# A change to a kernel

A Trainium2 kernel in raw Bass. Each change is traced through the code before it is run; then its result is given, and at the end why.

## The inputs

From the reference program:

~~~python
kernel_name = 'mk_lm_tower_d2_tok_ids768_r4_53eee7'
~~~

The reference program's inputs, by name, type and shape:

~~~text
x: int32 [16, 128]
mask_BS_i1_0: int32 [16, 128]
L0_tok_tok_table: float32 [30522, 192]
L0_tok_seg_table: float32 [2, 192]
L0_tok_pos_table: float32 [128, 192]
L0_tok_gamma: float32 [192]
L0_tok_beta: float32 [192]
L0_attn_w_norm1: float32 [192]
L0_attn_W_in: float32 [384, 192]
L0_attn_W_gate: float32 [384, 192]
L0_attn_W_xproj: float32 [128, 384]
L0_attn_W_dt: float32 [384, 96]
L0_attn_b_dt: float32 [384]
L0_attn_A_log: float32 [384, 16]
L0_attn_D_skip: float32 [384]
L0_attn_W_out: float32 [192, 384]
L0_attn_w_ffn_norm: float32 [192]
L0_attn_W_up: float32 [512, 192]
L0_attn_W_gate_ffn: float32 [512, 192]
L0_attn_W_down: float32 [192, 512]
L0_ffn_W1: float32 [8, 768, 192]
L0_ffn_b1: float32 [8, 768]
L0_ffn_W2: float32 [8, 192, 768]
L0_ffn_b2: float32 [8, 192]
L0_ffn_Wr1: float32 [192, 192]
L0_ffn_br1: float32 [192]
L0_ffn_Wr2: float32 [8, 192]
L0_ffn_br2: float32 [8]
L1_attn_c_attn_w: float32 [192, 576]
L1_attn_c_attn_b: float32 [576]
L1_attn_c_proj_w: float32 [192, 192]
L1_attn_c_proj_b: float32 [192]
L1_ffn_gate_w: float32 [16, 192]
L1_ffn_w1: float32 [16, 512, 192]
L1_ffn_w2: float32 [16, 192, 512]
L1_ffn_w3: float32 [16, 512, 192]
L1_ffn_sw1: float32 [1024, 192]
L1_ffn_sw2: float32 [192, 1024]
L1_ffn_sw3: float32 [1024, 192]
~~~

## The kernel

This version passes the check below. Parts that the changes do not touch are left out, as marked.

~~~python
import itertools
from contextlib import ExitStack
import concourse.bass as bass
from concourse import mybir
F32 = mybir.dt.float32
I32 = mybir.dt.int32
BF16 = mybir.dt.bfloat16
ACT = mybir.ActivationFunctionType
ALU = mybir.AluOpType
AXX = mybir.AxisListType.X
ds = bass.ds
P = 128
B = 16
D = 192
KH = 96
CT = 4
NCH = B // CT
CN = CT * P
NST = 16
DG = 3
FF0 = 4
E0, E1 = 8, 16
# ... lines 23 to 28 left out
def blocks_needed(experts):
    n = 2 * B * P // P + experts - 1
    return n + n % 2
NB0, NB1 = blocks_needed(E0), blocks_needed(E1)
REG = (B + 1) * P
C_ID, C_TRI, C_ONE, C_CAUSAL = 0, 128, 256, 384
C_REV = 512
# ... lines 36 to 42 stand in the diff
V_N1, V_NF, V_BR1, V_BDT, V_DSK, V_BQK, V_ALOG, V_END = 0, 2, 4, 6, 9, 12, 18, 18 + DG * NST
def tower(nc, tok, seg, tok_tab, seg_tab, pos_tab, consts, rows, cols, w_pick, w_in, w_gate, w_x, w_dt, w_out,
          w_up, w_gf, w_down, w_r1, w_r2, w_qk, w_v, w_proj, w_g, w_s1, w_s3, w_s2, e0_in, e0_out, e1_in, e1_out,
          out):
    with ExitStack() as ctx:
        def sb(name, shape, dt=F32):
            return ctx.enter_context(nc.sbuf_tensor(name, shape, dt))
# ... lines 50 to 60 stand in the diff
        row = sb("row", [P, R_END])
        col = sb("col", [P, V_END])
        pos = sb("pos", [P, D])
        pick = sb("pick", [P, K_END])
        wreg = sb("wreg", [P, 7936])
        def carve(shapes):
# ... lines 67 to 80 left out
        wr2 = sb("wr2", [KH, 2, E0])
        wg = sb("wg", [KH, 2, E1])
        ew_in_all = [sb(f"ew_in{k}", [P, 2048]) for k in range(2)]
        ew_out = [sb(f"ew_out{k}", [P, EF0 * D + EF0 + D]) for k in range(2)]
        mr = sb("mr", [P, CT, D])
        nr = sb("nr", [P, CT, D])
        xT = sb("xT", [KH, 2, CN])
        xTF_all = sb("xTF", [P, 2 * CN])
        xTF = xTF_all[0:KH, :].rearrange("p (k t) -> p k t", k=2)
        xd = xTF_all[:, 0:CN]
        l_rms = sb("l_rms", [P, CT])
        n_rstd = sb("n_rstd", [P, CT])
        n_shift = sb("n_shift", [P, CT])
        x_rms = sb("x_rms", [P, B])
        st = sb("st", [P, 2 * CT, 6])
        mv = sb("mv", [P, 2 * CT, 2])
        vv, vh, yy, tt = [sb(n, [P, 2 * CT]) for n in ("vv", "vh", "yy", "tt")]
        ti = sb("ti", [P, 2 * CT], I32)
        arena = sb("arena", [P, 24576])
        def part(n, words, parts=P):
            return arena[0:parts, n:n + words]
        def wide(n):
            return part(n * 1536, 1536).rearrange("p (g t) -> p g t", g=DG)
        zT, dtT, uT = [wide(0), wide(1)], wide(2), [wide(4), wide(5)]
        upT = [part(4608 + CN * n, CN) for n in range(2)]
        tA, yT = wide(6), wide(7)
        dec = [part(12288 + 1024 * n, 1024) for n in range(3)]
        hid = [part(15360 + 1024 * n, 1024) for n in range(3)]
        raw = [part(18432, 1024), part(19456, 1024), ew_in_all[1][:, 0:1024]]
        hc = [ew_in_all[0][:, 0:1024], ew_in_all[0][:, 1024:2048], ew_out[0][:, 0:1024], ew_out[1][:, 0:1024]]
        actT0 = part(20480, FF0 * CN).rearrange("p (f t) -> p f t", f=FF0)
# ... lines 112 to 119 stand in the diff
        sm = [part(n, H * P).rearrange("p (b a k) -> p b a k", b=4, a=3) for n in (10240, 13824)]
        pT = [part(n, H * P).rearrange("p (h q) -> p h q", h=H) for n in (11776, 15360)]
        xTS = xTF
        rden = part(13312, H)
        smax = part(13328, H)
        actT1 = part(17920, SF * CN).rearrange("p (f t) -> p f t", f=SF)
        EW = 11264
        e_in = [[w[0:KH, :] for w in ew_in_all] + [part(EW + step * x, n, KH) for x in range(2)]
                for step, n in ((2886, 1536), (2816, 2048))]
# ... lines 129 to 135 stand in the diff
        sc1 = sb("sc1", [P, B, E1])
        sc0 = sc1[:, :, 0:E0]
        hot_all = [sb(f"hot{r}", [P, B * E1]) for r in range(2)]
        row_f = sb("row_f", [P, 2, B])
        row_i = sb("row_i", [P, 2, B], I32)
# ... lines 141 to 151 stand in the diff
            return part(9216 + 256 * n, words)
        def tiles_by(words, t0, nt, ne):
            return words[:, t0 * ne:(t0 + nt) * ne].rearrange("p (t e) -> p t e", e=ne)
        ident = cst[:, C_ID:C_ID + P]
        bproj_b = row[:, R_BP:R_BP + D].rearrange("p (a d) -> p a d", a=1).broadcast_to((P, CT, D))
        s_idx, s_sm, s_wa, s_wb = sem("s_idx"), sem("s_sm"), sem("s_wa"), sem("s_wb")
        s_emb = [sem(f"s_emb{c}") for c in range(3)]
        s_ready, s_neg = sem("s_ready"), sem("s_neg")
# ... lines 160 to 165 left out
        s_raw, s_dtw = [sem(f"s_raw{k}") for k in range(3)], [sem(f"s_dtw{g}") for g in range(DG)]
# ... lines 167 to 171 left out
        s_mask, s_rank, s_row, s_dl, s_ex, s_zid, s_pos, s_gw, s_zero = [[sem(f"{n}{m}") for m in range(2)] for n in
                                                                    ("s_mask", "s_rank", "s_row", "s_dl", "s_ex", "s_zid", "s_pos", "s_gw", "s_zero")]
        s_scat = [sem(f"s_scat{m}") for m in range(2)]
# ... lines 175 to 180 left out
        s_bt, s_bx, s_bh, s_ba, s_by, s_yb = [[sem(f"{n}{m}") for m in range(2)] for n in ("s_bt", "s_bx", "s_bh", "s_ba", "s_by", "s_yb")]
        s_bg = sem("s_bg")
        s_ybf = [sem(f"s_ybf{k}") for k in range(2)]
        s_yo = [[sem(f"s_yo_{m}{k}") for k in range(2)] for m in range(2)]
        s_g = [sem(f"s_g{m}") for m in range(2)]
        t_xn, t_xnT, t_xT, t_qk, t_qkT, t_v, t_vr = [sem(n) for n in ("t_xn", "t_xnT", "t_xT", "t_qk", "t_qkT", "t_v", "t_vr")]
# ... lines 187 to 192 stand in the diff
        U_BANK, Y_BANK, W_BANKS = (0, 2), 6, (7, 5, 4)
        def place(k):
            c, n = divmod(k, PAIRS)
            g, m = divmod(n, PAIRS // DG)
            return c, g, m // 2, m % 2
        enter_at = {0: [("eturn", 0), ("eturn", 1)], 1: [("egate", 0)], 2: [("egate", 1)], 3: [("egate", 2)], 6: [("ez", 0)],
# ... lines 199 to 233 left out
        HT, HN = CT // 2, CN // 2
# ... lines 235 to 240 left out
        def _(sp):
            sp.dma_start(tok_i[:, :], tok).then_inc(s_idx, 16)
            sp.dma_start(seg_i[:, :], seg).then_inc(s_idx, 16)
            small = [(pos[:, :], pos_tab), (row[:, :], rows.broadcast_to((P, R_END))), (col[:, :], cols), (cst[:, :], consts)]
# ... lines 245 to 249 left out
            for dst, src in small:
                sp.dma_start(dst, src).then_inc(s_sm, 16)
            for dst, src in first:
                sp.dma_start(dst, src).then_inc(s_wa, 16)
            def expert_loads(m, ne, nb, t_in, t_out, n_in, n_out):
                sp.wait_ge(s_zid[m], 1)
                sp.dma_start(sorted_rows[m][ne * REG:ne * REG + P, :], zero[:, :]).then_inc(s_zero[m], 16)
                with sp.Fori(0, ne // 2) as e:
                    at = [sp.value_load(zid[0:1, ds(e * 2 + k, 1)], min_val=0, max_val=ne * REG - P) for k in range(2)]
                    for r in at:
                        sp.dma_start(sorted_rows[m][ds(r, P), :], zero[:, :]).then_inc(s_zero[m], 16)
                sp.wait_ge(s_pos[m], 1)
                with sp.Fori(0, nb // 4) as i:
                    for j in range(4):
                        e = sp.value_load(eid[0:1, ds(i * 4 + j, 1)], min_val=0, max_val=ne - 1)
                        sp.wait_ge(s_w1f[j], i + QUADS[m] + 1)
                        sp.nop(nofuse=True)
                        sp.dma_start(e_in[m][j][:, 0:n_in], t_in[ds(e, 1), :, :].rearrange("a p n -> (a p) n"))\
                          .then_inc(s_w1[j], 16)
                        sp.wait_ge(s_w2f[j], i + QUADS[m] + 1)
                        sp.nop(nofuse=True)
                        sp.dma_start(e_out[m][j][:, 0:n_out], t_out[ds(e, 1), :, :].rearrange("a p n -> (a p) n"))\
                          .then_inc(s_w2[j], 16)
            def store_dt(c, g):
                sp.wait_ge(s_dt, DG * c + g + 1)
                for r in range(4):
                    sp.dma_start(dt_rows[c][4 * g:4 * g + 4, r // 2, :, (r % 2) * CN:(r % 2 + 1) * CN],
                                 dtT[32 * r:32 * r + 32, g, :]).then_inc(s_dtw[g], 16)
            def spread_dt(k):
                c, g, i, half = place(k)
                if k % 8 == 0:
                    sp.wait_ge(s_dtw[g], 64 * (c + 1))
                if k >= 3:
                    sp.wait_ge(s_dec, 2 * (k - 2))
                sp.dma_start(raw[k % 3], dt_rows[c][4 * g + i, half:half + 1].broadcast_to((NST, 8, 2 * CN))).then_inc(s_raw[k % 3], 16)
            for g in range(DG):
                store_dt(0, g)
            for k in range(NCH * PAIRS):
                c, n = divmod(k, PAIRS)
                if c + 1 < NCH and n in (21, 22, 23):
                    store_dt(c + 1, n - 21)
                spread_dt(k)
# ... lines 292 to 299 stand in the diff
                  .then_inc(s_out, 16)
            sp.wait_ge(s_out, NCH * 16)
        @block.gpsimd
        def _(pool):
            pool.wait_ge(s_idx, 32)
            def embed(c, tiles=range(CT)):
                for t in [c * CT + j for j in tiles]:
                    pool.indirect_dma_start(h_rows[:, t, :], None, tok_tab, bass.IndirectOffsetOnAxis(tok_i[:, t:t + 1], 0))\
                        .then_inc(s_emb[min(c, 2)], 16)
                    pool.indirect_dma_start(x_rows[:, t, :], None, seg_tab, bass.IndirectOffsetOnAxis(seg_i[:, t:t + 1], 0))\
                        .then_inc(s_emb[min(c, 2)], 16)
            def spread_row(ap, n):
                return ap.rearrange("p (a d) -> p a d", a=1).broadcast_to((P, n * CT, D))
            def embed_sum(c):
                h = h_rows[:, c * CT:(c + 1) * CT, :]
                pool.tensor_tensor(h, h, x_rows[:, c * CT:(c + 1) * CT, :], ALU.add)
                pool.drain()
            def embed_pos(c):
                h = h_rows[:, c * CT:(c + 1) * CT, :]
                pool.tensor_tensor(h, h, spread_row(pos[:, :], 1), ALU.add)
                pool.drain().then_inc(s_fsum, 1)
            def embed_gamma(c):
                h = h_rows[:, c * CT:(c + 1) * CT, :]
                pool.tensor_tensor(h, h, spread_row(row[:, R_GAM:R_GAM + D], 1), ALU.mult)
                pool.drain()
            def embed_beta(c):
                h = h_rows[:, c * CT:(c + 1) * CT, :]
                pool.tensor_tensor(h, h, spread_row(row[:, R_BET:R_BET + D], 1), ALU.add)
# ... lines 328 to 337 stand in the diff
                pool.tensor_tensor(dtT[:, g, :], dtT[:, g, :], tA[:, g, :], ALU.add)
                pool.drain().then_inc(s_dt, 1)
            def gate_z(c, g):
                pool.wait_ge(s_raws, DG * (c - 1) + g + 1)
                z = zT[c % 2][:, g, :]
                pool.tensor_tensor(z, z, tA[:, g, :], ALU.mult)
                pool.drain().then_inc(s_z, 1)
            def scale_z(c, g):
                pool.tensor_tensor(uT[c % 2][:, g, :], dtT[:, g, :], zT[c % 2][:, g, :], ALU.mult).then_inc(s_u, 1)
            def add_mamba(c, x):
                rows, mine = slice(c * CT + 2 * x, c * CT + 2 * x + 2), slice(2 * x, 2 * x + 2)
                pool.wait_ge(s_mr, 2 * c + x + 1)
                pool.tensor_tensor(h_rows[:, rows, :], h_rows[:, rows, :], mr[:, mine, :], ALU.add).then_inc(s_hm, 1)
            def leave_act(c, f):
                pool.wait_ge(s_up, FF0 * c + f + 1)
                pool.tensor_tensor(actT0[:, f, :], actT0[:, f, :], upT[f % 2], ALU.mult).then_inc(s_act, 1)
            def add_scores_bias(c):
                pool.wait_ge(s_sc0, c + 1)
                sc = sc0[:, c * CT:(c + 1) * CT, :]
                pool.tensor_tensor(sc, sc, row[:, R_BR2:R_BR2 + E0].rearrange("p (a e) -> p a e", a=1).broadcast_to((P, CT, E0)),
                                   ALU.add).then_inc(s_ch, 1)
            def weigh_hidden(k):
# ... lines 360 to 365 left out
                pool.tensor_tensor(hc[k % 4].rearrange("p (x t) -> p x t", x=2), hid[k % 3].rearrange("p (x t) -> p x t", x=2),
                                   Ct[c % 2].rearrange("p (a t) -> p a t", a=1).broadcast_to((P, 2, CN)), ALU.mult)\
# ... lines 368 to 371 left out
            pool.wait_ge(s_emb[0], 2 * CT * 16)
# ... lines 373 to 377 left out
            pool.wait_ge(s_emb[1], 2 * CT * 16)
# ... lines 379 to 388 left out
            for c in range(NCH):
                for n in range(PAIRS):
                    weigh_hidden(c * PAIRS + n)
                    if c == 0:
                        if n < CT:
                            embed(3, (n,))
                        if n == 5:
                            pool.wait_ge(s_emb[2], 4 * CT * 16)
# ... lines 397 to 430 left out
                        leave_act(c - 1, (14, 15, 20, 21).index(n))
                    if c == NCH - 1:
                        if n in (12, 14):
                            leave_act(c - 1, n - 12)
                            leave_act(c - 1, n - 11)
# ... lines 436 to 476 stand in the diff
            act.activation(neg_a, col[:, V_ALOG:V_END].rearrange("p (g s) -> p g s", g=DG), ACT.Exp).then_inc(s_neg, 1)
            act.wait_ge(s_ready, 1)
            def filled(*job):
                bank, n = seats[job]
                act.wait_ge(s_wfull[bank], n + 1)
                return bank
            def enter_scale(c):
                act.wait_ge(s_rms, c + 1)
                for j in range(CT):
                    t = c * CT + j
                    act.activation(nr[:, j, :], x_rows[:, t, :], ACT.Copy, scale=x_rms[:, t:t + 1])
# ... lines 488 to 545 left out
            def leave_down(c, x):
                b = filled("ldown", c, x)
                rows = slice(c * CT + 2 * x, c * CT + 2 * x + 2)
                act.activation(h_rows[:, rows, :], ps[:, b, 0:2 * D].rearrange("p (j d) -> p j d", j=2), ACT.Copy)\
                   .then_inc(s_wfree[b], 1)
                act.drain().then_inc(s_hx, 1)
            def leave_norm(c):
                act.wait_ge(s_ln, c + 1)
                for j in range(CT):
                    t = c * CT + j
                    act.activation(x_rows[:, t, :], h_rows[:, t, :], ACT.Identity, bias=n_shift[:, j:j + 1], scale=n_rstd[:, j:j + 1])
# ... lines 557 to 565 left out
            def leave_score(c, _):
                b = filled("lscore", c, 0)
                act.activation(sc0[:, c * CT:(c + 1) * CT, :], ps[:, b, 0:CT * E0].rearrange("p (j e) -> p j e", e=E0), ACT.Copy)\
                   .then_inc(s_wfree[b], 1)
                act.drain().then_inc(s_sc0, 1)
            def decay(k):
# ... lines 572 to 574 left out
                for x in range(2):
                    j = (g * 4 + i) * 4 + 2 * half + x
                    act.wait_ge(s_raw[k % 3], 16 * (k // 3 + 1))
                    o = dec[k % 3][:, x * CN:(x + 1) * CN].rearrange("p (b t) -> p b t", b=CT)
                    t = raw[k % 3][:, x * CN:(x + 1) * CN].rearrange("p (b t) -> p b t", b=CT)
# ... lines 580 to 638 left out
            def route_exp(m, ne):
                act.wait_ge(s_dl[m], 1)
                act.activation(rb(3, B), rb(2, B), ACT.Exp)
                if m:
                    act.activation(rb(5, B * ne), rb(4, B * ne), ACT.Exp)
                act.drain().then_inc(s_ex[m], 1)
            def load_row(m, ne, b, k, turn):
                act.wait_ge(s_xbf[k], turn)
                act.nop(nofuse=True)
                r = act.value_load(rid[0:1, b], min_val=0, max_val=ne * REG)
                act.dma_start(xb[k], sorted_rows[m][ds(r, P), :]).then_inc(s_xb[k], 16)
            def first_rows(m, ne):
                act.wait_ge(s_pos[m], 1)
                act.wait_ge(s_zero[m], (ne + 1) * 16)
                act.wait_ge(s_scat[m], 2 * B * 16)
                for k in range(2):
                    load_row(m, ne, slice(k, k + 1), k, HALVES[m] + 1)
            route_exp(0, E0)
            first_rows(0, E0)
            def relu_quad(i, more):
                for j in range(4):
                    k, w = j % 2, e_out[0][j]
                    if k == 0 and (more or j == 0):
                        for n in range(2):
                            load_row(0, E0, ds(i * 4 + j + 2 + n, 1), n, i * 2 + j // 2 + 2)
# ... lines 664 to 669 left out
            with act.Fori(0, NB0 // 4 - 1) as i:
                relu_quad(i, True)
            relu_quad(NB0 // 4 - 1, False)
# ... lines 673 to 700 left out
            with act.Fori(1, NCH) as i:
# ... lines 702 to 704 left out
            route_exp(1, E1)
            for f in range(3, SF):
                shared_silu(NCH - 1, f, last_banks)
            first_rows(1, E1)
            def silu_pair(i, more):
                if more:
                    for k in range(2):
                        load_row(1, E1, ds(i * 2 + 2 + k, 1), k, i + HALVES[1] + 2)
# ... lines 713 to 720 left out
        def _(pe):
# ... lines 722 to 861 left out
            pe.wait_ge(s_ready, 1)
# ... lines 863 to 938 left out
            def expert_blocks(m, nb, fg, gated):
                if m == 0:
                    for k in range(2):
                        pe.sem_inc(s_xbf[k], 1)
                    for j in range(4):
                        pe.sem_inc(s_w1f[j], 1)
                        pe.sem_inc(s_w2f[j], 1)
# ... lines 946 to 1000 left out
            def attention_chunk(i, first, final):
# ... lines 1002 to 1076 left out
                if final:
                    pe.wait_ge(t_act, (i - 1) * SF + SF)
                    route_ranks(1, E1, 1, (NCH - 1) * CT, 0)
# ... lines 1080 to 1084 left out
                for j in range(CT):
                    last = accumulate(ps[:, 6, j * E1:(j + 1) * E1], [(xTS[:, k, j * P:(j + 1) * P], wg[:, k, :]) for k in range(2)])
# ... lines 1087 to 1091 left out
            with pe.Fori(1, NCH - 1) as i:
# ... lines 1093 to 1100 left out
            route_ranks(1, E1, 2, CT, 6)
            route_totals(1, E1, 7)
# ... lines 1103 to 1109 left out
            expert_blocks(1, NB1, EF1, True)
        @block.vector
        def _(ve):
            def rstd(out, n, eps, rms):
                v, h, y, t = vv[:, 0:n], vh[:, 0:n], yy[:, 0:n], tt[:, 0:n]
                if rms:
                    ve.tensor_tensor(t, mv[:, 0:n, 0], mv[:, 0:n, 0], ALU.mult)
                    ve.drain()
                    ve.scalar_tensor_tensor(out=v, in0=t, scalar=eps, in1=mv[:, 0:n, 1], op0=ALU.add, op1=ALU.add)
                else:
                    ve.tensor_scalar(v, mv[:, 0:n, 1], eps, None, ALU.add)
                ve.drain()
                ve.tensor_scalar(ti[:, 0:n], v.bitcast(I32), 1, None, ALU.logical_shift_right)
                ve.tensor_scalar(h, v, -0.5, None, ALU.mult)
                ve.drain()
                ve.tensor_scalar(y.bitcast(I32), ti[:, 0:n], -1.0, float(0x5f3759df), ALU.mult, ALU.add)
                for step in range(3):
                    ve.drain()
                    ve.tensor_tensor(t, y, y, ALU.mult)
                    ve.drain()
                    ve.tensor_tensor(t, t, h, ALU.mult)
                    ve.drain()
                    ve.scalar_tensor_tensor(out=out if step == 2 else y, in0=t, scalar=1.5, in1=y, op0=ALU.add, op1=ALU.mult)
# ... lines 1133 to 1140 left out
            def norm(dst, src, eps, rms=False, n=CT):
                moments(src, n)
                rstd(yy[:, 0:n], n, eps, rms)
                for j in range(n):
                    if rms:
                        ve.tensor_scalar(dst[:, j, :], src[:, j, :], yy[:, j:j + 1], None, ALU.mult)
                    else:
                        ve.tensor_scalar(dst[:, j, :], src[:, j, :], mv[:, j, 0:1], yy[:, j:j + 1], ALU.subtract, ALU.mult)
# ... lines 1149 to 1152 left out
            ve.memset(zero[:, :], 0.0)
# ... lines 1154 to 1157 left out
            for g in range(DG):
                ve.tensor_scalar(diag_d[:, g, :], ident, col[:, V_DSK + g:V_DSK + g + 1], None, ALU.mult)
# ... lines 1160 to 1165 left out
            def embed_rows(c, n):
                ve.wait_ge(s_femb, c + n)
                x = x_rows[:, c * CT:(c + n) * CT, :]
# ... lines 1169 to 1171 left out
                ve.tensor_tensor(tt[:, 0:m], yy[:, 0:m], yy[:, 0:m], ALU.mult)
                ve.drain()
                ve.tensor_tensor(mv[:, 0:m, 1], tt[:, 0:m], mv[:, 0:m, 1], ALU.mult)
# ... lines 1175 to 1182 left out
            def leave_norm(c):
# ... lines 1184 to 1186 left out
                ve.scalar_tensor_tensor(out=n_shift[:, :], in0=mv[:, 0:CT, 0], scalar=-1.0, in1=n_rstd[:, :], op0=ALU.mult, op1=ALU.mult)
                ve.drain().then_inc(s_ln, 1)
            def route_picks(m, ne, t0, nt):
                sc = sc1[:, t0:t0 + nt, 0:ne]
                hot = [tiles_by(h[:, :], t0, nt, ne) for h in hot_all]
                tmp, rest, before = [tiles_by(rt(n), 0, nt, ne) for n in (0, 3, 2)]
                both = tiles_by(rt(1), 0, nt, ne)
                key = rt(4, nt)
                rev = cst[:, C_REV:C_REV + ne].rearrange("p (a e) -> p a e", a=1).broadcast_to((P, nt, ne))
                def per_tile(ap):
                    return ap.rearrange("p (t a) -> p t a", a=1).broadcast_to((P, nt, ne))
                for r, scores in ((0, sc), (1, rest)):
                    top = best[:, r, t0:t0 + nt]
                    ve.tensor_reduce(top, scores, AXX, ALU.max)
# ... lines 1201 to 1203 left out
                    ve.tensor_tensor(tmp, tmp, rev, ALU.mult)
                    ve.drain()
                    ve.tensor_reduce(key, tmp, AXX, ALU.max)
# ... lines 1207 to 1209 left out
                    if r == 0:
                        ve.scalar_tensor_tensor(out=rest, in0=hot[0], scalar=NEG, in1=sc, op0=ALU.mult, op1=ALU.add)
                        ve.drain()
                ve.tensor_tensor(both, hot[0], hot[1], ALU.add)
                ve.tensor_copy(before[:, 0, :], seen_all[:, 0:ne])
                ve.drain()
                for t in range(nt):
                    after = before[:, t + 1, :] if t + 1 < nt else seen_all[:, 0:ne]
                    ve.tensor_tensor(after, before[:, t, :], both[:, t, :], ALU.add)
                    ve.drain()
                ve.drain().then_inc(s_mask[m], 1)
            def route_places(m, ne, n, t0, nt, bank, seat_free=None):
                ve.wait_ge(s_rank[m], n)
                where = tiles_by(rt(0), 0, nt, ne)
                first = cst[:, C_REG:C_REG + ne].rearrange("p (a e) -> p a e", a=1).broadcast_to((P, nt, ne))
                ve.tensor_tensor(where, ps[:, bank, 0:nt * ne].rearrange("p (t e) -> p t e", e=ne), first, ALU.add)
# ... lines 1226 to 1229 left out
                for r in range(2):
                    ve.tensor_tensor(tiles_by(rt(3 + r), 0, nt, ne), where, tiles_by(hot_all[r][:, :], t0, nt, ne), ALU.mult)
                ve.drain()
                for r in range(2):
                    ve.tensor_reduce(row_f[:, r, t0:t0 + nt], tiles_by(rt(3 + r), 0, nt, ne), AXX, ALU.add)
                ve.drain()
                ve.tensor_copy(row_i[:, :, t0:t0 + nt], row_f[:, :, t0:t0 + nt])
# ... lines 1237 to 1243 stand in the diff
                ve.tensor_tensor(over, total.rearrange("p (e a) -> p e a", a=1).broadcast_to((P, ne, B)),
                                 cst[:, C_THR:C_THR + B].rearrange("p (a t) -> p a t", a=1).broadcast_to((P, ne, B)), ALU.is_gt)
                ve.tensor_tensor(zid[:, 0:ne], total[0:1, :], cst[0:1, C_REG:C_REG + ne], ALU.add)
                ve.drain().then_inc(s_zid[m], 1)
                ve.tensor_reduce(blocks, over, AXX, ALU.add)
                ve.drain()
                ve.tensor_tensor_scan(last, cst[:, C_ONE:C_ONE + ne], blocks, 0.0, ALU.mult, ALU.add)
                ve.drain()
                past, theirs = [arena[0:1, n:n + nb * ne].rearrange("p (b e) -> p b e", e=ne) for n in (15360, 16384)]
                num, done = [arena[0:1, n:n + nb] for n in (17408, 17472)]
                block = cst[0:1, C_BLK:C_BLK + nb]
                ve.tensor_tensor(past, last[0:1, :].rearrange("p (a e) -> p a e", a=1).broadcast_to((1, nb, ne)),
                                 block.rearrange("p (b a) -> p b a", a=1).broadcast_to((1, nb, ne)), ALU.is_le)
                ve.drain()
                ve.tensor_tensor(theirs, past, blocks[0:1, :].rearrange("p (a e) -> p a e", a=1).broadcast_to((1, nb, ne)), ALU.mult)
                ve.tensor_reduce(num, past, AXX, ALU.add)
                ve.drain()
                ve.tensor_reduce(done, theirs, AXX, ALU.add)
                ve.tensor_scalar(eid[:, 0:nb], num, float(ne - 1), None, ALU.min)
                ve.drain()
                ve.tensor_tensor(done, block, done, ALU.subtract)
                ve.tensor_scalar(num, num, float(REG), None, ALU.mult)
                ve.drain()
                ve.scalar_tensor_tensor(out=num, in0=done, scalar=float(P), in1=num, op0=ALU.mult, op1=ALU.add)
# ... lines 1268 to 1287 stand in the diff
                if m:
                    ve.tensor_tensor(tiles_by(rb(4), 0, B, ne), sc1[:, :, :],
                                     first.rearrange("p (t a) -> p t a", a=1).broadcast_to((P, B, ne)), ALU.subtract)
                ve.drain().then_inc(s_dl[m], 1)
                ve.wait_ge(s_ex[m], 1)
                if m:
                    ve.tensor_reduce(rb(6, B), tiles_by(rb(5), 0, B, ne), AXX, ALU.add)
                else:
                    ve.tensor_scalar(rb(6, B), rb(3, B), 1.0, None, ALU.add)
                ve.drain()
                ve.reciprocal(gate_w[:, 0, :], rb(6, B))
                ve.drain()
                ve.tensor_tensor(gate_w[:, 1, :], gate_w[:, 0, :], rb(3, B), ALU.mult)
                ve.drain().then_inc(s_gw[m], 1)
            def scan_pair(k):
# ... lines 1303 to 1307 left out
                ve.tensor_tensor(bx, bx, Bt[c % 2].rearrange("p (a t) -> p a t", a=1).broadcast_to((P, 2, CN)), ALU.mult)
# ... lines 1309 to 1312 left out
                ve.tensor_tensor_scan(hid[k % 3], dec[k % 3], bx.rearrange("p x t -> p (x t)"), 0.0, ALU.mult, ALU.add)\
# ... lines 1314 to 1317 left out
            ve.tensor_scalar(neg_a, neg_a, -1.0, None, ALU.mult)
            ve.drain().then_inc(s_ready, 1)
            for g in range(DG):
# ... lines 1321 to 1323 left out
                ve.tensor_tensor(zT[0][:, g, :], ps[:, bank, :], tA[:, g, :], ALU.mult).then_inc(s_wfree[bank], 1)
# ... lines 1325 to 1327 left out
            for k in range(NCH * PAIRS):
# ... lines 1329 to 1340 left out
                if c == NCH - 1:
                    if n == 10:
                        ve.wait_ge(s_ch, 2)
                        route_picks(0, E0, 0, 2 * CT)
                    if n == 13:
                        bank = seats["rank", c - 1, 1][0]
                        route_places(0, E0, 1, 0, 2 * CT, bank, s_wfree[bank])
# ... lines 1348 to 1351 left out
            def half_rows(x):
                ve.wait_ge(h_op, x + 1)
                rows, mine = half_tiles(x)
                ve.tensor_tensor(mr[:, mine, :], x_rows[:, rows, :], ps[:, 4 * x, 0:HT * D].rearrange("p (j d) -> p j d", j=HT), ALU.add)
# ... lines 1356 to 1358 left out
                ve.tensor_tensor(h_rows[:, rows, :], h_rows[:, rows, :], mr[:, mine, :], ALU.add)
            def half_xT(x):
                ve.wait_ge(h_hfT, x + 1)
                for k in range(2):
                    ve.tensor_scalar(xT[:, k, half_cols(x)], ps[0:KH, 4 * x + 1, k * HN:(k + 1) * HN],
                                     col[0:KH, V_NF + k:V_NF + k + 1], None, ALU.mult)
                ve.drain().then_inc(s_fT, 1)
            def half_act(x, f):
                ve.wait_ge(s_sl, (LAST + x) * FF0 + f + 1)
                o = actT0[:, f, half_cols(x)]
                ve.tensor_tensor(o, o, ps[:, 4 * x + 2 + f % 2, 0:HN], ALU.mult).then_inc(s_act, 1)
            def half_norm(x):
                ve.wait_ge(h_dn, x + 1)
                rows, mine = half_tiles(x)
                ve.tensor_tensor(h_rows[:, rows, :], h_rows[:, rows, :], ps[:, 4 * x, 0:HT * D].rearrange("p (j d) -> p j d", j=HT), ALU.add)
                ve.drain()
                norm(x_rows[:, rows, :], h_rows[:, rows, :], LN_EPS, n=HT)
# ... lines 1376 to 1380 left out
            def half_scores(x):
                ve.wait_ge(h_sc, x + 1)
                rows, mine = half_tiles(x)
                ve.tensor_tensor(sc0[:, rows, :], ps[:, 4 * x + 3, 0:HT * E0].rearrange("p (j e) -> p j e", e=E0),
                                 row[:, R_BR2:R_BR2 + E0].rearrange("p (a e) -> p a e", a=1).broadcast_to((P, HT, E0)), ALU.add)
                ve.drain().then_inc(s_ch, 1)
            ve.wait_ge(s_ch, LAST)
            route_picks(0, E0, 2 * CT, CT)
            half_rows(0)
            half_xT(0)
            route_places(0, E0, 2, 2 * CT, CT, 6)
# ... lines 1392 to 1407 left out
            route_picks(0, E0, 3 * CT, CT)
            route_places(0, E0, 3, 3 * CT, CT, 6)
            route_blocks(0, E0, 4, NB0, 5)
            route_weights(0, E0)
            def expert_rows_out(m, nb, gated):
                if m == 0:
                    for k in range(2):
                        ve.sem_inc(s_ybf[k], 1)
                def turn(i, h):
                    for k in range(2):
# ... lines 1418 to 1423 stand in the diff
                        for k in range(2):
                            ve.wait_ge(s_bg, i * 4 + 2 * h + k + 1)
                            ve.tensor_tensor(hbT[k][:, 0:EF1, :], hbT[k][:, 0:EF1, :],
                                             ps[:, 2 + 2 * k, :].rearrange("p (f t) -> p f t", f=EF1), ALU.mult)
                            ve.drain().then_inc(s_ba[m], 1)
                    if h == 0:
                        turn(i, 1)
                    elif more:
                        turn(i + 1, 0)
                    for k in range(2):
# ... lines 1434 to 1439 stand in the diff
                            last = ve.tensor_tensor(yb[k], ps[:, 5 + k, 0:D], e_out[0][j][:, EF0 * D + EF0:EF0 * D + EF0 + D], ALU.add)
                        last.then_inc(s_yb[m], 1)
                        ve.drain().then_inc(s_w2f[j], 1)
                turn(0, 0)
                with ve.Fori(0, nb // 4 - 1) as i:
                    pair(i, 0, True)
                    pair(i, 1, True)
                pair(nb // 4 - 1, 0, True)
                pair(nb // 4 - 1, 1, False)
# ... lines 1449 to 1459 stand in the diff
            ve.memset(vr[:, :, :, HD:HD + 1], 1.0)
            def joined(i):
                ve.wait_ge(s_ready, i + 2)
                hr = lambda j: h_rows[:, ds(i * CT + j, 1), :]
                add_experts(0, hr, hr, i * CT)
                norm(ar, h_rows[:, ds(i * CT, CT), :], LN_EPS)
                ve.drain().then_inc(t_xn, 1)
            def shared_mul(i, f, banks):
                ve.wait_ge(t_u, i * SF + f + 1)
                ve.wait_ge(t_sl, i * SF + f + 1)
                ve.tensor_tensor(actT1[:, f, :], actT1[:, f, :], ps[:, banks[f][1], :], ALU.mult).then_inc(t_act, 1)
            def shared_rows(i, bank):
                ve.wait_ge(t_dn, i + 1)
                h = h_rows[:, ds(i * CT, CT), :].rearrange("p (b j) d -> p b j d", b=2)
                ve.tensor_tensor(h, h, rows_of(bank), ALU.add)
                ve.drain().then_inc(t_ch, 1)
            def attention_chunk(i, first, more):
                chunk = h_rows[:, ds(i * CT, CT), :]
# ... lines 1478 to 1483 left out
                ve.tensor_tensor(chunk, chunk, bproj_b, ALU.add)
                if more:
                    joined(i + 1)
                else:
                    route_picks(1, E1, 0, (NCH - 1) * CT)
                ve.wait_ge(t_v, i + 1)
                for b in range(2):
                    ve.tensor_tensor(vr[:, 2 * b:2 * b + 2, :, 0:HD],
                                     ps[:, b, 0:2 * D].rearrange("p (t h d) -> p t h d", t=2, h=H),
                                     row[:, R_BV:R_BV + D].rearrange("p (a h d) -> p a h d", a=1, h=H).broadcast_to((P, 2, H, HD)),
                                     ALU.add)
# ... lines 1495 to 1497 left out
                def masked(t):
# ... lines 1499 to 1501 left out
                    ve.tensor_tensor(sm[t % 2], ps[:, 2:6, 0:3 * P].rearrange("p b (a k) -> p b a k", a=3), causal, ALU.add)
                    ve.drain().then_inc(t_ms, 1)
                    ve.tensor_reduce(smax.rearrange("p (b a) -> p b a", b=4), sm[t % 2], AXX, ALU.max)
                    ve.drain()
                    ve.tensor_tensor(sm[t % 2], sm[t % 2], smax.rearrange("p (b a k) -> p b a k", b=4, k=1)
                                     .broadcast_to((P, 4, 3, P)), ALU.subtract)
                    ve.drain().then_inc(t_sm, 1)
                def over_sums(t):
# ... lines 1510 to 1513 left out
                    ve.tensor_tensor(nr[:, t, :].rearrange("p (h d) -> p h d", h=H), o[:, :, 0:HD],
                                     rden.rearrange("p (h a) -> p h a", a=1).broadcast_to((P, H, HD)), ALU.mult)
# ... lines 1516 to 1529 left out
                rows = chunk.rearrange("p (b j) d -> p b j d", b=2)
                ve.tensor_tensor(rows, rows, rows_of(4), ALU.add)
# ... lines 1532 to 1534 left out
                ve.tensor_copy(x_rows[:, ds(i * CT, CT), :], nr[:, :, :])
                if not first:
                    shared_rows(i - 1, 2)
                if not more:
                    route_places(1, E1, 1, 0, (NCH - 1) * CT, 0)
# ... lines 1540 to 1543 left out
                ve.tensor_copy(sc1[:, ds(i * CT, CT), :], ps[:, 6, 0:CT * E1].rearrange("p (j e) -> p j e", e=E1))
                ve.drain().then_inc(t_rsr, 1)
            ve.memset(seen_all[:, :], 0.0)
            joined(0)
            attention_chunk(0, True, True)
            with ve.Fori(1, NCH - 1) as i:
                attention_chunk(i, False, True)
            attention_chunk(NCH - 1, False, False)
            route_picks(1, E1, (NCH - 1) * CT, CT)
            for f in range(3):
                shared_mul(NCH - 1, f, last_banks)
            route_places(1, E1, 2, (NCH - 1) * CT, CT, 6)
            route_blocks(1, E1, 3, NB1, 7)
            route_weights(1, E1)
# ... lines 1558 to 1560 left out
            expert_rows_out(1, NB1, True)
            with ve.Fori(0, NCH) as i:
                ve.wait_ge(s_ready, i + NCH + 2)
                hr = lambda j: h_rows[:, ds(i * CT + j, 1), :]
                add_experts(1, hr, hr, i * CT)
                ve.drain().then_inc(s_fin, 1)
def kernel(**inputs):
    import numpy as np
# ... lines 1569 to 1571 left out
    a = {k: np.asarray(v) for k, v in inputs.items()}
# ... lines 1573 to 1576 left out
    def columns(v, p):
        o = np.zeros((P, v.size // p), v.dtype)
        o[:p] = v.reshape(-1, p).T
        return o
    c = np.zeros((P, C_END), np.float32)
    i = np.arange(P)
    c[:, C_ID:C_ID + P] = i[:, None] == i
    c[:, C_TRI:C_TRI + P] = i[:, None] < i
    c[:, C_ONE:C_ONE + P] = 1
    c[:, C_CAUSAL:C_CAUSAL + P] = np.where(i[:, None] >= i, 0, NEG)
    c[:, C_REV:C_REV + 16] = 16 - np.arange(16)
# ... lines 1588 to 1593 stand in the diff
        w_pick[:, K_SUM + 32 * n:K_SUM + 32 * n + 32] = 8 * n + i[:, None] % 8 == np.arange(32)
    for n in range(2):
        w_pick[KH:, K_BC + n * P:K_BC + (n + 1) * P] = np.arange(32)[:, None] == NST * n + i // 8
    rows = np.concatenate([a["L0_tok_gamma"], a["L0_tok_beta"], a["L1_attn_c_attn_b"][2 * D:], a["L1_attn_c_proj_b"],
                           a["L0_ffn_br2"]])[None]
    def strips(w):
        o = np.zeros((w.shape[0], H, 32), w.dtype)
# ... lines 1601 to 1603 left out
    bqk = np.concatenate([strips(ba[:, :D]), strips(ba[:, D:2 * D])], 1)[0]
    cols = np.concatenate([columns(a["L0_attn_w_norm1"], KH), columns(a["L0_attn_w_ffn_norm"], KH),
# ... lines 1606 to 1608 left out
    e0_in = np.stack([halves(w.T).reshape(KH, -1) for w in a["L0_ffn_W1"]])
    e0_out = np.stack([np.concatenate([groups(w2.T).reshape(P, -1), columns(b1, P), np.broadcast_to(b2, (P, D))], 1)
                       for w2, b1, b2 in zip(a["L0_ffn_W2"], a["L0_ffn_b1"], a["L0_ffn_b2"])])
    e1_in = np.stack([np.concatenate([halves(w1.T).reshape(KH, -1), halves(w3.T).reshape(KH, -1)], 1)
                      for w1, w3 in zip(a["L1_ffn_w1"], a["L1_ffn_w3"])])
    e1_out = np.stack([groups(w2.T).reshape(P, -1) for w2 in a["L1_ffn_w2"]])
    named = dict(
        tok=a["x"].T, seg=a["mask_BS_i1_0"].T, tok_tab=a["L0_tok_tok_table"], seg_tab=a["L0_tok_seg_table"],
        pos_tab=a["L0_tok_pos_table"], consts=c, rows=rows, cols=cols, w_pick=w_pick,
# ... lines 1618 to 1621 left out
        w_qk=halves(np.concatenate([strips(wa[:, :D]), strips(wa[:, D:2 * D])], 1)), w_v=halves(wa[:, 2 * D:]),
# ... lines 1623 to 1625 left out
    named = {k: np.ascontiguousarray(v) for k, v in named.items()}
    nc = bacc.Bacc("TRN2", target_bir_lowering=False, num_devices=1)
    args = [nc.dram_tensor("in_" + k, v.shape, _mybir.dt.from_np(v.dtype), kind="ExternalInput").ap() for k, v in named.items()]
    out = nc.dram_tensor("out_0", (B, P, D), F32, kind="ExternalOutput").ap()
# ... lines 1630 to 1632 left out
~~~

## The check

Each version is built for the chip and then run in the instruction-level simulator with its race detector on. The run must end, and the outputs must be finite and agree with the reference within bounds. A version can fail by a data race, a semaphore race, a deadlock, NaN or inf, wrong values, a read of memory that it has not written, or a refusal by the build. The simulator fills memory that was never written with NaN and refuses most reads of bytes that still belong to an earlier tile. The race detector takes semaphore waits and drains, with what follows from them, as order. Queue order serves between TensorE's matmuls and transposes, except in the row-tile case below; on another engine it does not order a compute instruction's write after an earlier compute instruction's read, whatever the distance. It also counts as data races, when nothing orders them, two engines on one PSUM bank and 32-partition quadrant, reads included; two matmuls from different row tiles of one tiling mode into one bank and quadrant; and two Pool instructions in which different Q7 cores both read or both write the same 16 partitions, the cores being counted from each operand's start partition. A wait on an engine's compute instruction covers its earlier compute instructions. Most reads of SBUF or PSUM bytes last written under another tensor's name are refused, padding included.

## Change 1, to the kernel above

~~~diff
--- before.py
+++ after.py
@@ -36,7 +36,8 @@
 C_THR = C_REV + 16
 C_BLK = C_THR + 16
 C_REG = C_BLK + NB1
-C_END = C_REG + E1
+C_TOK = C_REG + E1
+C_END = C_TOK + B
 PAIRS = 2 * DG * P // 32
 K_U, K_SUM, K_BC, K_END = 0, 4 * P, 5 * P, 7 * P
 R_GAM, R_BET, R_BV, R_BP, R_BR2, R_END = 0, D, 2 * D, 3 * D, 4 * D, 4 * D + E0
@@ -50,11 +51,12 @@
         def sem(name):
             return ctx.enter_context(nc.semaphore(name))
         ps = ctx.enter_context(nc.psum_tensor("ps", [P, 8, 512], F32))
-        sorted_rows = [nc.dram_tensor(f"sorted{n}", (ne * REG + P, D), F32, kind="Internal").ap() for n, ne in ((0, E0), (1, E1))]
+        sorted_rows = [nc.dram_tensor(f"sorted{n}", (ne * REG + P, D + 1), F32, kind="Internal").ap() for n, ne in ((0, E0), (1, E1))]
         dt_rows = [nc.dram_tensor(f"dt{c}", (DG * 4, 2, 8, 2 * CN), F32, kind="Internal").ap() for c in range(NCH)]
-        expert_rows = [nc.dram_tensor(f"expert{n}", (nb * P, D), F32, kind="Internal").ap() for n, nb in ((0, NB0), (1, NB1))]
+        token_rows = [nc.dram_tensor(f"token{n}", (2 * B * P + 2, D), F32, kind="Internal").ap() for n in range(2)]
         h_rows = sb("h_rows", [P, B, D])
-        x_rows = sb("x_rows", [P, B, D])
+        x_all = sb("x_all", [P, B, D + 1])
+        x_rows = x_all[:, :, 0:D]
         tok_i = sb("tok_i", [P, B], I32)
         seg_i = sb("seg_i", [P, B], I32)
         cst = sb("cst", [P, C_END])
@@ -112,8 +114,7 @@
         hr = actT0[0:KH, 0:2, :]
         Bt = [part(22528 + 1024 * n, CN) for n in range(2)]
         Ct = [part(23040 + 1024 * n, CN) for n in range(2)]
-        g1 = part(0, B * D).rearrange("p (t d) -> p t d", t=B)
-        g2 = part(B * D, B * D).rearrange("p (t d) -> p t d", t=B)
+        both = part(0, 2 * B * D).rearrange("p (t w) -> p t w", t=B)
         ar = mr
         qkT = part(6144, 6 * CN).rearrange("p (f t) -> p f t", f=6)
         vr = part(9216, CT * H * (HD + 1)).rearrange("p (t h d) -> p t h d", t=CT, h=H)
@@ -129,7 +130,7 @@
         e_out = [[w[:, :] for w in ew_out] + [part(EW + step * x + n, step - n) for x in range(2)]
                  for step, n in ((2886, 1536), (2816, 2048))]
         QUADS, HALVES = (0, NB0 // 4), (0, NB0 // 2)
-        xb = [part(6144 + 256 * k, D) for k in range(2)]
+        xb = [part(6144 + 256 * k, D + 1) for k in range(2)]
         xbT = [part(6656 + 256 * k, 2 * P, KH).rearrange("p (k t) -> p k t", k=2) for k in range(2)]
         hbT = [part(7168 + 768 * k, EF0 * P).rearrange("p (f t) -> p f t", f=EF0) for k in range(2)]
         yb = [part(8704 + 256 * k, D) for k in range(2)]
@@ -141,11 +142,12 @@
         seen_all = sb("seen", [P, E1])
         best = sb("best", [P, 2, B])
         gate_w = sb("gate_w", [P, 2, B])
-        pos_i = sb("pos_i", [P, 2, B], I32)
+        ids = [sb(f"ids{k}", [P, 1]) for k in range(4)]
+        ids_i = [sb(f"ids_i{k}", [P, 1], I32) for k in range(2)]
         eid = sb("eid", [1, NB1], I32)
         rid = sb("rid", [1, NB1], I32)
         zid = sb("zid", [1, E1], I32)
-        zero = sb("zero", [P, D])
+        zero = sb("zero", [P, D + 1])
         def rt(n, words=192):
             return ew_in_all[1][:, 1024 + 192 * n:1024 + 192 * n + words]
         def rb(n, words=256):
@@ -187,6 +189,7 @@
         t_s, t_ms, t_sm, t_p, t_pt, t_pT, t_o, t_or = [sem(n) for n in ("t_s", "t_ms", "t_sm", "t_p", "t_pt", "t_pT", "t_o", "t_or")]
         t_oT, t_oTs, t_pr, t_fn, t_fnT, t_fT = [sem(n) for n in ("t_oT", "t_oTs", "t_pr", "t_fn", "t_fnT", "t_fT")]
         t_rs, t_rsr, t_g, t_u, t_sl, t_act, t_dn, t_ch = [sem(n) for n in ("t_rs", "t_rsr", "t_g", "t_u", "t_sl", "t_act", "t_dn", "t_ch")]
+        s_chunk, CHUNK_AT = s_dtw + [s_idx], (256, 256, 256, 32)
         s_fin, s_out = sem("s_fin"), sem("s_out")
         ctx.enter_context(nc.allow_non_contiguous_dma("small vectors"))
         block = ctx.enter_context(nc.Block())
@@ -292,8 +295,20 @@
             sp.wait_ge(s_ch, NCH + 1)
             for dst, src in later:
                 sp.dma_start(dst, src).then_inc(s_wb, 16)
+            def token_loads(m, nb):
+                for k in range(2):
+                    sp.wait_ge(s_yo[m][k], 16 * (nb // 2))
+                for c in range(NCH):
+                    rows = token_rows[m][2 + 2 * c * CN:2 + 2 * (c + 1) * CN, :]
+                    sp.dma_start(both[:, c * CT:(c + 1) * CT, :].rearrange("p t (r d) -> p t r d", r=2),
+                                 rows.rearrange("(t p r) d -> p t r d", p=P, r=2)).then_inc(s_chunk[c], 16)
+                for c in range(NCH):
+                    sp.wait_ge(s_chunk[c], CHUNK_AT[c] + 16 * (m + 1))
+                    sp.sem_inc(s_ready, 1)
             expert_loads(0, E0, NB0, e0_in, e0_out, 2 * EF0 * P, EF0 * D + EF0 + D)
+            token_loads(0, NB0)
             expert_loads(1, E1, NB1, e1_in, e1_out, 4 * EF1 * P, EF1 * D)
+            token_loads(1, NB1)
             for c in range(NCH):
                 sp.wait_ge(s_fin, c + 1)
                 sp.dma_start(out[c * CT:(c + 1) * CT].rearrange("t p d -> p t d"), h_rows[:, c * CT:(c + 1) * CT, :])\
@@ -328,10 +343,14 @@
                 pool.drain().then_inc(s_femb, 1)
             def scatter(m, n, t0, nt):
                 pool.wait_ge(s_row[m], n)
-                for t in range(t0, t0 + nt):
-                    for r in range(2):
+                for r in range(2):
+                    pool.tensor_scalar(x_all[:, t0:t0 + nt, D:D + 1], cst[:, C_TOK + t0:C_TOK + t0 + nt].rearrange("p (t a) -> p t a", a=1),
+                                       float(r + 2), None, ALU.add)
+                    pool.drain()
+                    for t in range(t0, t0 + nt):
                         pool.indirect_dma_start(sorted_rows[m], bass.IndirectOffsetOnAxis(row_i[:, r, t:t + 1], 0),
-                                                x_rows[:, t, :], None).then_inc(s_scat[m], 16)
+                                                x_all[:, t, :], None).then_inc(s_scat[m], 16)
+                    pool.wait_ge(s_scat[m], (2 * t0 + (r + 1) * nt) * 16)
             def add_steps(c, g):
                 if g == 0:
                     pool.wait_ge(s_sp, c + 1)
@@ -436,41 +455,22 @@
                         if n == 22:
                             add_scores_bias(c - 1)
             def store_blocks(m, nb):
-                def issue(b, k, count):
+                def issue(k, count):
                     pool.wait_ge(s_yb[m], count)
-                    pool.nop(nofuse=True)
-                    pool.dma_start(expert_rows[m][ds(b * P, P), :], yb[k]).then_inc(s_yo[m][k], 16)
+                    pool.indirect_dma_start(token_rows[m], bass.IndirectOffsetOnAxis(ids_i[k][:, 0:1], 0), yb[k], None)\
+                        .then_inc(s_yo[m][k], 16)
                 def release(k, count):
                     pool.wait_ge(s_yo[m][k], count)
-                    pool.nop(nofuse=True)
                     pool.drain().then_inc(s_ybf[k], 1)
-                issue(0, 0, 1)
-                with pool.Fori(0, nb // 2 - 1) as i:
-                    issue(i * 2 + 1, 1, i * 2 + 2)
-                    release(0, i * 16 + 16)
-                    issue(i * 2 + 2, 0, i * 2 + 3)
-                    release(1, i * 16 + 16)
-                issue(nb - 1, 1, nb)
-                release(0, 16 * (nb // 2))
-                release(1, 16 * (nb // 2))
-            def gather(m):
-                pool.wait_ge(s_gw[m], 1)
-                def joined(c):
-                    pool.wait_ge(s_g[c % 2], (2 * m + c // 2 + 1) * 2 * CT * 16)
-                    pool.sem_inc(s_ready, 1)
-                for c in range(NCH):
-                    for n in range(2 * CT):
-                        t, r = c * CT + n // 2, n % 2
-                        pool.indirect_dma_start((g1, g2)[r][:, t, :], None, expert_rows[m],
-                                                bass.IndirectOffsetOnAxis(pos_i[:, r, t:t + 1], 0)).then_inc(s_g[c % 2], 16)
-                        if c and n == 2:
-                            joined(c - 1)
-                joined(NCH - 1)
+                for i in range(nb // 2):
+                    for k in range(2):
+                        issue(k, i * 2 + k + 1)
+                    for k in range(2):
+                        release(k, i * 16 + 16)
             for m, nb, parts in ((0, NB0, ((1, 0, 8), (2, 8, 4), (3, 12, 4))), (1, NB1, ((1, 0, 12), (2, 12, 4)))):
                 for n, t0, nt in parts:
                     scatter(m, n, t0, nt)
                 store_blocks(m, nb)
-                gather(m)
         @block.scalar
         def _(act):
             act.wait_ge(s_sm, 4 * 16)
@@ -1237,7 +1237,7 @@
                 ve.drain().then_inc(s_row[m], 1)
             def route_blocks(m, ne, n, nb, bank):
                 ve.wait_ge(s_rank[m], n)
-                total, blocks, last, shift = rb(0, ne), rb(3, ne), rb(4, ne), rb(5, ne)
+                total, blocks, last = rb(0, ne), rb(3, ne), rb(4, ne)
                 over = rb(6, ne * B).rearrange("p (e t) -> p e t", e=ne)
                 ve.tensor_copy(total, ps[:, bank, 0:ne])
                 ve.drain()
@@ -1268,20 +1268,6 @@
                 ve.drain()
                 ve.tensor_scalar(rid[:, 0:nb], num, float(ne * REG), None, ALU.min)
                 ve.drain().then_inc(s_pos[m], 1)
-                ve.tensor_tensor(shift, last, blocks, ALU.subtract)
-                ve.drain()
-                ve.scalar_tensor_tensor(out=shift, in0=shift, scalar=float(P), in1=cst[:, C_REG:C_REG + ne],
-                                        op0=ALU.mult, op1=ALU.subtract)
-                ve.drain()
-                moved = tiles_by(rb(6), 0, B, ne)
-                for r in range(2):
-                    ve.tensor_tensor(moved, tiles_by(hot_all[r][:, :], 0, B, ne),
-                                     shift.rearrange("p (a e) -> p a e", a=1).broadcast_to((P, B, ne)), ALU.mult)
-                    ve.drain()
-                    ve.tensor_reduce(rb(7, B), moved, AXX, ALU.add)
-                    ve.drain()
-                    ve.tensor_tensor(pos_i[:, r, :], rb(7, B), row_f[:, r, :], ALU.add)
-                    ve.drain()
             def route_weights(m, ne):
                 first, second = best[:, 0, :], best[:, 1, :]
                 ve.tensor_tensor(rb(2, B), second, first, ALU.subtract)
@@ -1418,6 +1404,7 @@
                         ve.wait_ge(s_bt[m], i * 4 + 2 * h + k + 1)
                         ve.tensor_copy(xbT[k], ps[0:KH, 7 * k, 0:2 * P].rearrange("p (c t) -> p c t", c=2))\
                             .then_inc(s_bx[m], 1)
+                        ve.tensor_copy(ids[2 * h + k][:, :], xb[k][:, D:D + 1])
                         ve.drain().then_inc(s_xbf[k], 1)
                 def pair(i, h, more):
                     if gated:
@@ -1434,6 +1421,7 @@
                         j = 2 * h + k
                         ve.wait_ge(s_by[m], i * 4 + j + 1)
                         ve.wait_ge(s_ybf[k], i * 2 + HALVES[m] + h + 1)
+                        ve.tensor_scalar(ids_i[k][:, :], ids[j][:, :], float(k), None, ALU.max)
                         if gated:
                             last = ve.tensor_copy(yb[k], ps[:, 5 + k, 0:D])
                         else:
@@ -1449,11 +1437,11 @@
             expert_rows_out(0, NB0, False)
             def add_experts(m, dst, src, t0):
                 for j in range(CT):
-                    ve.scalar_tensor_tensor(out=dst(j), in0=g1[:, ds(t0 + j, 1), :], scalar=gate_w[:, 0, ds(t0 + j, 1)],
+                    ve.scalar_tensor_tensor(out=dst(j), in0=both[:, ds(t0 + j, 1), 0:D], scalar=gate_w[:, 0, ds(t0 + j, 1)],
                                             in1=src(j), op0=ALU.mult, op1=ALU.add)
                 ve.drain()
                 for j in range(CT):
-                    ve.scalar_tensor_tensor(out=dst(j), in0=g2[:, ds(t0 + j, 1), :], scalar=gate_w[:, 1, ds(t0 + j, 1)],
+                    ve.scalar_tensor_tensor(out=dst(j), in0=both[:, ds(t0 + j, 1), D:2 * D], scalar=gate_w[:, 1, ds(t0 + j, 1)],
                                             in1=dst(j), op0=ALU.mult, op1=ALU.add)
                 ve.drain()
             causal = cst[:, C_CAUSAL:C_CAUSAL + P].rearrange("p (a b k) -> p a b k", a=1, b=1).broadcast_to((P, 4, 3, P))
@@ -1588,6 +1576,7 @@
     c[:, C_THR:C_THR + B] = P * np.arange(B)
     c[:, C_BLK:C_BLK + NB1] = np.arange(NB1)
     c[:, C_REG:C_REG + E1] = REG * np.arange(E1)
+    c[:, C_TOK:C_TOK + B] = 2 * (P * np.arange(B)[None] + i[:, None])
     w_pick = np.zeros((P, K_END), np.float32)
     for n in range(4):
         w_pick[:, K_U + n * P:K_U + (n + 1) * P] = i[:, None] % 32 == 8 * n + i % 8
~~~

### Trace

1. Hunks in order.
- Constants: C_TOK holds 16 new columns of `cst`; C_END goes from 608 to 624 (NB1 = 32+15 = 47, made even, 48).
- Buffers: `sorted_rows` is D+1 wide, `expert_rows` becomes `token_rows` (4098 rows), `x_all` [P,16,193] has `x_rows` as a slice, `both` takes arena words 0..6143, and `xb` is 193 words.
- Tiles: `ids`, `ids_i` replace `pos_i`, and `zero` is 193 wide.
- Semaphores: `s_chunk` reuses `s_dtw` and `s_idx`.
- SP: `token_loads`, now incrementing `s_ready`.
- Pool: `scatter` writes the id column and waits; `store_blocks` scatters; `gather` is gone.
- Vector: the shift code is gone; `ids` copy, `ids_i` write, `both` in `add_experts`.
- Host: the C_TOK table.

2. Row numbers. C_TOK gives 2(128t+p), and `scatter` adds r+2, so token n and rank r get 2n+r+2: at least 2, at most 2·2047+3 = 4097, inside 4098 rows. The loads take rows 2+1024c..2+1024(c+1) as `(t p r) d -> p t r d`; with p=128, r=2, t is 4. Token 128(4c+t)+p, rank r lands in `both[p, 4c+t, 192r..]`. That matches `0:D` with gate 0 and `D:2*D` with gate 1. fp32 holds these integers exactly, and the int32 output form is the one already used for `eid`.

3. Are padding rows defined in column D? `zero` is memset over `zero[:, :]`, all 193 columns, and is stored over 128 rows past each expert's total and at ne·REG. A block reads at most 127 rows past the total, and unused blocks read ne·REG. Their id is 0. `max(id, k)` sends them to row 0 or 1, never loaded. Real ids are at least 2 and survive the max. Every token has two ranks, so all rows 2..4097 are written before the load.

4. Do the trash rows collide? Within one DMA the repeated row keeps one writer's data, as the Trainium skill on DMA says of repeated scatter indices in a plain copy; here a block's padding rows all carry the same data (zeroed rows through one expert), and nobody reads it. Blocks of k=0 and k=1 can be in flight together, but use rows 0 and 1. Two successive blocks of one k are separated by `pool.wait_ge(s_yo[m][k], count)` in `release`.

5. Scatter by hand, m=0. Part (1,0,8): r=0 writes 8 ids, drains, issues 8 DMAs, waits (0+8)·16=128; r=1 rewrites after that wait, then waits 256. Part (2,8,4): (16+4)·16=320, then 384. Part (3,12,4): 448, 512. `first_rows` waits 2·16·16=512. m=1: 12 tiles give 192 and 384, then 4 tiles give 448 and 512. Each wait equals everything issued, so no partial count is trusted. The id column of the second rank is therefore not written under a running read. Pool `tensor_scalar` has SBUF operands of shape [P,nt,1]; `cst` is loaded before, since `s_row` follows Vector work that used it. Other writers of `x_rows` stop at column 191.

6. `store_blocks` by hand, nb=40. Vector writes `ids_i[k]`, then `yb[k]`, whose instruction carries `s_yb`. Is `ids_i` covered without a drain? The increment sits on the later instruction of the same engine, and a wait on it covers earlier ones. Pool waits 1, 2, then releases at 16, 16; a middle trip i=10 waits 21, 22 and releases at 176; the last, i=19, waits 39, 40 and releases at 320. `s_ybf[k]` starts at 1 and reaches 21; Vector's turn q waits q+1 in m=0 and 20+q+1 in m=1. The totals agree. The overwrite of `ids_i[k]` stands after that `s_ybf` wait, hence after the DMA that read it.

7. `ids` lifetime. `turn(0,0)` fills 0,1. `pair(i,0)` calls `turn(i,1)`, filling 2,3, then reads 0,1. `pair(i,1)` calls `turn(i+1,0)`, filling 0,1, then reads 2,3. Write to read is closed by the drain with `s_xbf`; read to overwrite by the drain with `s_w2f[j]`. The read of `xb[k][:, D:D+1]` follows the `s_bt` wait, which follows the transposes of the loaded tile, and precedes the `s_xbf` release.

8. Reused semaphores. `store_dt` adds 4·16 per chunk, 256 per g in total; SP itself waited up to 256. `s_idx` stands at 32 and was waited on by Pool at its start. One DMA per chunk gives 272/48, then 288/64 for m=1, equal to CHUNK_AT+16(m+1). Could an old wait meet a new increment? The new DMAs issue after `s_yo` is full, long after those waits by the data chain.

9. `s_ready`: Vector makes 1, SP then 2..5, and 6..9 for m=1. `joined(i)` waits i+2, the tail i+6. SP now blocks between the two expert loads: does layer 0 need anything behind that point? `s_yo[0]` needs only loads already issued; `expert_loads(1)` needs `s_zid[1]`, produced later. No cycle.

10. Removed waits. `s_gw` guarded `pos_i`, now absent; `gate_w` is written, drained and read on Vector. `both` is written once both `s_yo[m][k]` are at 16·nb/2, so Vector, PE and ACT uses of arena 0..6143 precede it through `s_yb`, and for m=1 the `add_experts(0)` reads too. The SP reads of `dtT` ended at the 256 waits. After the removed shift block, `route_weights` starts behind the `s_pos` drain.

11. `xb` is 193 words at pitch 256: 6144..6336 and 6400..6592, below `xbT` at 6656 and above `both`, which ends at 6144. The name `both` in `route_picks` is local.

12. Space. Net growth is 16+16+1+4+2−32 = 7 words, 28 bytes, plus possible padding. The printed tensors sum to roughly 53,000 words against about 53,248, but lines 67 to 80 are left out, so the total cannot be formed. Left-out users of `x_rows` could also object to the 193 stride if they merge tile and column; no printed line does.

13. Weighing: no fault follows from the printed lines. The riskiest new access is the `ids_i[k]` offset read by the scatter, closed by `last.then_inc(s_yb[m], 1)` and the `s_ybf` wait. The residual risk is SBUF space or an unseen reshape. The version is expected to pass.

Verdict before the run: it passes the check (chance of passing: 84 in 100).

### Result

The version passed the check. It also gave the right result on a Trainium2 chip.

## Why change 1 passed

A near version failed with a data race:

~~~text
RaceCondition: Single-core race (core 0)
WRITE(token0) without proper synchronization with prior op WRITE(token0) that updates s_yo_00 to 16, but this WRITE only waited on s_yo_00 >= 0. Both are SDMA packets (numbered per (queue, engine) ring, over the whole run, in the order their producers registered them): prior is packets on SWDGE queue 0 (qPoolDynamic) engines 2,3,4,5,6,7,8,9,10,11,12,13,14,15 (#64 on engine 0); current is packets on SWDGE queue 0 (qPoolDynamic) engines 0,1,2,3,4,5,6,7,8,9,10,11,12,13,14,15 (#65 on engine 0): the two DMAs spray these bytes over their engines differently (or the simulator does not know which engi [cut]
[cut]
~~~

From that version to this one (the hunks that bear on the fault; one other is left out):

~~~diff
--- before.py
+++ after.py
@@ -54,5 +54,5 @@
         sorted_rows = [nc.dram_tensor(f"sorted{n}", (ne * REG + P, D + 1), F32, kind="Internal").ap() for n, ne in ((0, E0), (1, E1))]
         dt_rows = [nc.dram_tensor(f"dt{c}", (DG * 4, 2, 8, 2 * CN), F32, kind="Internal").ap() for c in range(NCH)]
-        token_rows = [nc.dram_tensor(f"token{n}", (2 * B * P + 1, D), F32, kind="Internal").ap() for n in range(2)]
+        token_rows = [nc.dram_tensor(f"token{n}", (2 * B * P + 2, D), F32, kind="Internal").ap() for n in range(2)]
         h_rows = sb("h_rows", [P, B, D])
         x_all = sb("x_all", [P, B, D + 1])
@@ -300,5 +300,5 @@
                     sp.wait_ge(s_yo[m][k], 16 * (nb // 2))
                 for c in range(NCH):
-                    rows = token_rows[m][1 + 2 * c * CN:1 + 2 * (c + 1) * CN, :]
+                    rows = token_rows[m][2 + 2 * c * CN:2 + 2 * (c + 1) * CN, :]
                     sp.dma_start(both[:, c * CT:(c + 1) * CT, :].rearrange("p t (r d) -> p t r d", r=2),
                                  rows.rearrange("(t p r) d -> p t r d", p=P, r=2)).then_inc(s_chunk[c], 16)
@@ -346,5 +346,5 @@
                 for r in range(2):
                     pool.tensor_scalar(x_all[:, t0:t0 + nt, D:D + 1], cst[:, C_TOK + t0:C_TOK + t0 + nt].rearrange("p (t a) -> p t a", a=1),
-                                       float(r + 1), None, ALU.add)
+                                       float(r + 2), None, ALU.add)
                     pool.drain()
                     for t in range(t0, t0 + nt):
@@ -1422,5 +1422,5 @@
                         ve.wait_ge(s_by[m], i * 4 + j + 1)
                         ve.wait_ge(s_ybf[k], i * 2 + HALVES[m] + h + 1)
-                        ve.tensor_copy(ids_i[k][:, :], ids[j][:, :])
+                        ve.tensor_scalar(ids_i[k][:, :], ids[j][:, :], float(k), None, ALU.max)
                         if gated:
                             last = ve.tensor_copy(yb[k], ps[:, 5 + k, 0:D])
~~~

The place most likely to break is the padding row of `token_rows`. A block's unused slots read zeroed rows, so their id is 0, and `issue(0, ...)` and `issue(1, ...)` put two scatters in flight before any `release`. This version keeps them apart with `ve.tensor_scalar(ids_i[k][:, :], ids[j][:, :], float(k), None, ALU.max)`: padding goes to row 0 for k=0 and row 1 for k=1. Real ids start at 2 (`float(r + 2)`), the tensor has `2 * B * P + 2` rows, and the load starts at row 2. Two scatters of one k are parted by `pool.wait_ge(s_yo[m][k], count)`.

The near version copied the ids unchanged, so padding of both k went to row 0. Its message names two unordered writes of `token0`, the prior one updating `s_yo_00` to 16. The later is likely the first k=1 scatter; the message does not name its instruction or the shared row. The rule, that one SWDGE queue does not order the writes of two DMAs and that a wait on the completion semaphore does, comes from the Trainium skill's DMA page, and the message agrees. The one hunk left out is not printed, so it cannot be judged here; the listing gives it as not bearing on the fault.

The trace in hindsight. Step 4 decided it: k=0 and k=1 scatters overlap but "use rows 0 and 1", and one k waits for itself. That is exactly what the near version lacked. The recounts hold: 4097 as the highest row, scatter waits 128 to 512, `s_yo` 320, `s_chunk` 272/48 then 288/64, `s_ready` 2..5 and 6..9, growth of 7 words. Step 12, and step 5's statement that other writers of `x_rows` stop at column 191, rested partly on left-out lines; the pass settles the space doubt and shows no fault from the 193-word stride.

To carry over. When a gather is turned into scatters that overlap in flight, check where padding entries land: each scatter that writes padding and can be in flight with another needs its own trash row, and the real rows and the load must be kept apart from all of them.
